# A change to a kernel

A Trainium2 kernel in raw Bass. Each change is traced through the code before it is run; then its result is given, and at the end why.

## The inputs

From the reference program:

~~~python
kernel_name = 'mk_metaformer_d2_conv_nhwc128_5f3189'
~~~

The reference program's inputs, by name, type and shape:

~~~text
x: float32 [64, 56, 56, 128]
L0_conv_qkv_weight: float32 [384, 128]
L0_conv_qkv_bias: float32 [384]
L0_conv_proj_weight: float32 [128, 128]
L0_conv_proj_bias: float32 [128]
L0_conv_rel_bias_table: float32 [169, 4]
L0_ffn_W: float32 [128, 128]
L0_ffn_V: float32 [128, 128]
L0_ffn_gamma: float32 [128]
L0_ffn_beta: float32 [128]
L1_conv_Wf: float32 [128, 128]
L1_conv_bf: float32 [128]
L1_conv_Wi: float32 [128, 128]
L1_conv_bi: float32 [128]
L1_conv_Wd: float32 [128, 128]
L1_conv_bd: float32 [128]
L1_conv_A_real: float32 [64, 7, 7]
L1_conv_A_imag: float32 [64, 7, 7]
L1_conv_B_real: float32 [64, 7, 7]
L1_conv_B_imag: float32 [64, 7, 7]
L1_ffn_gate_w: float32 [64, 128]
L1_ffn_gate_b: float32 [64]
L1_ffn_weight1: float32 [64, 129, 512]
L1_ffn_weight2: float32 [64, 513, 128]
~~~

## The kernel

This version passes the check below. Parts that the changes do not touch are left out, as marked.

~~~python
from contextlib import ExitStack
import numpy as np
import concourse.bass as bass
from concourse import mybir
ALU = mybir.AluOpType
ACT = mybir.ActivationFunctionType
AX = mybir.AxisListType
F32 = mybir.dt.float32
BF16 = mybir.dt.bfloat16
P = 128
C = 128
H = W = 56
S = H * W
T = 2 * W
NT = S // T
GT = 4
NG = NT // GT
# ... lines 18 to 22 left out
HD = C // NH
E = 64
HID = 512
OS = 8
TOPK = 8
class Image:
    def __init__(self, idx, half, par):
        self.idx, self.half, self.par = idx, half, par
    def step(self, n):
        idx, par = self.idx + n, (self.par + n) % 2
        half = self.half + (n - par + self.par) // 2
        return Image(idx, half, par)
def wait(eng, sem, value):
    if isinstance(value, int) and value <= 0:
        return
    eng.wait_ge(sem, value)
# ... lines 39 to 51 stand in the diff
                    x1_d, xh_d, gram):
    sems = []
    with ExitStack() as ctx:
        def sb(name, shape, dt=F32):
            return ctx.enter_context(nc.sbuf_tensor(name, shape, dt))
        def ps(name, shape):
            return ctx.enter_context(nc.psum_tensor(name, shape, F32))
        def sem(name):
            s = nc.alloc_semaphore(name)
            sems.append(s)
            return s
# ... lines 63 to 89 left out
        nhalf = sb("nhalf", [T, GT])
        epst = sb("epst", [T, 2, GT])
        st = sb("st", [T, GT, 6])
        mean = [sb(f"mean{i}", [T, GT]) for i in range(2)]
        var = [sb(f"var{i}", [T, GT]) for i in range(2)]
        tmp = sb("tmp", [T, 2, GT])
        rst = [sb(f"rst{i}", [T, GT]) for i in range(2)]
# ... lines 97 to 105 left out
        pG = pO[:, 0, 264:264 + C + 1]
# ... lines 107 to 113 left out
        st_d = sem("st_d"); mo_d = sem("mo_d"); mo2_d = sem("mo2_d"); ag_d = sem("ag_d"); ep_d = sem("ep_d"); rs_d = sem("rs_d"); xn_d = sem("xn_d")
# ... lines 115 to 123 left out
        g_ps = sem("g_ps"); g_sb = sem("g_sb"); g_z = sem("g_z")
        N_CST = 9
        ORDER = [1, 2, 3, 4, 5, 0, 6]
        PROJ = {0: [0, 1], 1: [2], 2: [3], 3: [4], 4: [5], 5: [6]}
# ... lines 128 to 223 left out
        def _(dve):
# ... lines 225 to 240 left out
            rows = ident[0:T, 0:T].rearrange("p (r w) -> p r w", r=2)
# ... lines 242 to 344 left out
        def _(act):
# ... lines 346 to 358 left out
            def evacuate_qk(g, par):
                act.wait_ge(q_ps, g + 1)
                wait(act, s_ps, g - 1)
                act.activation(QT[par][:, 0:NW * L], pX[:, 0:NW * L], ACT.Identity, bias=qsb[:, 0:1],
                               scale=float(HD) ** -0.5).then_inc(q_sb, 1)
# ... lines 364 to 409 left out
        def _(pe):
# ... lines 411 to 461 left out
            def turn_x(n, k, g):
                pe.wait_ge(xn_d, n.idx * NG + k + 1)
# ... lines 464 to 486 left out
            def body(m, prev, main, nxt):
                n, q = m.step(1), m.step(-1)
                g0 = m.idx * NW
                for wi in range(NW):
# ... lines 491 to 506 left out
                    first = isinstance(m.idx, int) and m.idx == 0
                    older = (main and not (first and wi == 0)) or (prev and wi == 0)
                    if older:
                        done = (m.idx - 1) * NG + (PROJ[min(wi - 1, 5)][-1] + 1 if wi else 0)
                        wait(pe, x1_sb, done)
# ... lines 512 to 516 left out
                    if older:
                        wait(pe, g_sb, (m.idx - 1) * UNITS + sum(s <= wi for s in GRAM))
# ... lines 519 to 541 left out
def scan_phase(nc, B, x1_d, xh_d, gram, w_ffnT, v_ffnT, gamma, beta, w_gates, b_gates, dft, kernA, kernB,
               ident_d, ones_d, x3_d):
    NO = B // OS
    SLOTS = 8
    NX = 3
    K = T // SLOTS
    R = K // 2
    N = B * S
    Q = OS // 2
    HC = C // 2
    with ExitStack() as ctx:
        def sb(name, shape, dt=F32):
            return ctx.enter_context(nc.sbuf_tensor("s_" + name, shape, dt))
        def ps(name, shape):
            return ctx.enter_context(nc.psum_tensor("s_" + name, shape, F32))
        def sem(name):
            return ctx.enter_context(nc.semaphore("s_" + name))
        XT = [sb(f"XT{i}", [C, B, T]) for i in range(2)]
        U = [sb(f"U{i}", [C, T, B]) for i in range(2)]
        XQ = [sb(f"XQ{i}", [T, Q, C]) for i in range(2)]
# ... lines 562 to 575 stand in the diff
        sa = sb("sa", [T, HC])
        sc_ = sb("sc_", [T, HC])
        phalf = sb("phalf", [T, HC])
        nhalf = sb("nhalf", [P, C])
        epst = sb("epst", [T, OS])
        eps8 = sb("eps8", [T, HC])
        D = sb("D", [P, T])
        kern = sb("kern", [P, 4 * HC])
# ... lines 584 to 589 left out
        ident = sb("ident", [P, P])
        st = sb("st", [T, OS, 6])
        mean = sb("mean", [T, OS])
        var = sb("var", [T, OS])
# ... lines 594 to 600 stand in the diff
        pN = ps("pN", [P, 512])
        pG = [ps(f"pG{i}", [P, 512]) for i in range(3)]
        cst = sem("cst"); ini = sem("ini"); dch = sem("dch"); pch = sem("pch"); mmc = sem("mmc")
        b3d = sem("b3d"); bres_d = sem("bres_d"); ready = sem("ready"); splt = sem("splt")
        xq_ld = [sem(f"xq_ld{i}") for i in range(2)]
        x2_ld = [sem(f"x2_ld{i}") for i in range(NX)]
        x3_st = sem("x3_st")
        d_ld = sem("d_ld"); d_ps = sem("d_ps")
# ... lines 609 to 625 stand in the diff
        onesm = XNT[:].rearrange("p a b -> p (a b)")[:, 2 * C:3 * C]
        gam = XNT[:].rearrange("p a b -> p (a b)")[:, 3 * C:4 * C]
        bet = XNT[:].rearrange("p a b -> p (a b)")[:, 4 * C:5 * C]
# ... lines 629 to 644 left out
        def math_octet(j, s, conv, late):
            if s == 0:
                return ((j.idx - 1) * NO - 1, 1, j.par, late and NO == SLOTS)
            return ((j.idx - 1) * NO + s - 1, (s - 1) % 2, (j.par + 1) % 2, conv and s <= NO)
        @block.sync
        def _(sp):
            for dst, src in ((wg[:], w_gates), (ident[:], ident_d), (wt, w_ffnT), (vt, v_ffnT), (onesm, ones_d),
                             (gam, gamma.rearrange("(a c) -> a c", a=1).broadcast_to([P, C])),
# ... lines 653 to 656 left out
            for i, kd in enumerate((kernA, kernB)):
                re, im = kd[0], kd[1]
                o = 2 * HC * i
                sp.dma_start(kern[0:L, o:o + HC], re).then_inc(cst, 16)
                sp.dma_start(kern[0:L, o + HC:o + 2 * HC], im).then_inc(cst, 16)
                sp.dma_start(kern[64:64 + L, o:o + HC], im).then_inc(cst, 16)
                sp.dma_start(kern[64:64 + L, o + HC:o + 2 * HC], re).then_inc(cst, 16)
            sp.wait_ge(splt, 5)
            for i in range(3):
                sp.dma_start(b3[i:i + 1, :], bhi[:, i, :]).then_inc(b3d, 16)
            def tokens(dram, b0, n, c):
                return dram[b0:b0 + n, bass.ds(c * T, T), :].rearrange("b t c -> t b c")
            def load_x1(c, s):
                if s:
                    last = s - NX if s >= NX else max(x for x in range(NO) if x % NX == s % NX) - NO
                    wait(sp, dv, (c.idx * NO + last + 1) * NV)
                sp.dma_start(X2[s % NX][:], tokens(x1_d, OS * s, OS, c.idx)).then_inc(x2_ld[s % NX], 16)
            def body(j, prep, scan, conv, late):
                n, c = j.step(1), j.step(-1)
                for s in range(SLOTS):
                    if prep and s < NO:
                        for a in range(2):
                            o = n.idx * NO + s
                            wait(sp, xt_ps, o * 2 + a - 1)
                            sp.dma_start(XQ[a][:], tokens(xh_d, OS * s + Q * a, Q, n.idx)).then_inc(xq_ld[a], 16)
                    if conv and s + 1 < NO:
                        load_x1(c, s + 1)
                    o, par, cpar, there = math_octet(j, s, conv, late)
                    if there:
                        sp.wait_ge(dv, o * NV + NV)
                    if scan and s == 1:
                        sp.dma_start(D[:], dft[bass.ds(j.idx, 1), :, :].rearrange("a p t -> p (a t)")).then_inc(d_ld, 16)
# ... lines 689 to 695 stand in the diff
            sp.wait_ge(x3_st, NT * NO * 16)
        @block.gpsimd
        def _(pool):
            pool.memset(kern[:], 0.0).then_inc(ini, 1)
            pool.memset(nhalf[:], -0.5)
            pool.memset(epst[:], 1e-6)
            pool.memset(twentieth[:], 0.05)
            pool.memset(eps8[:], 1e-8)
# ... lines 704 to 710 stand in the diff
            pool.wait_ge(b3d, 48)
            def body(j, prep, scan, conv, late):
                c = j.step(-1)
                for s in range(SLOTS):
                    if scan and s == SLOTS - 2:
                        pool.wait_ge(raw_d, j.idx + 1)
                        wait(pool, bx_d, (j.idx - 1) * NO)
                        pb = par_b[j.par]
                        pool.tensor_tensor(pb[:, 0:HC], raw[:, 2 * HC:3 * HC], twentieth[:], ALU.mult)
                        pool.tensor_scalar(pb[:, HC:2 * HC], raw[:, 2 * HC:3 * HC], 0.05, None, ALU.mult)
                        pool.tensor_scalar(pb[:, 2 * HC:3 * HC], raw[:, 3 * HC:4 * HC], -0.05, None, ALU.mult)
                        pool.tensor_scalar(pb[:, 3 * HC:4 * HC], raw[:, 3 * HC:4 * HC], 0.05, None,
                                           ALU.mult).then_inc(pb_d, 1)
                        pool.wait_ge(pr_d, j.idx * 3 + 3)
                        pool.tensor_tensor(sa[:], sa[:], eps8[:], ALU.add).then_inc(pm_d, 1)
                        pool.wait_ge(pm_d, j.idx + 1)
                        pool.tensor_tensor(sa[:], sa[:], phalf[:], ALU.pow).then_inc(mag_d, 1)
# ... lines 728 to 737 stand in the diff
            dve.wait_ge(cst, 16 * 16)
            dve.tensor_scalar(brow[:, 0:C], brow[:, 0:C], 2.0, None, ALU.add).then_inc(splt, 1)
            dve.wait_ge(splt, 1)
            dve.tensor_copy(bhi[:, 0, :], brow).then_inc(splt, 1)
            dve.wait_ge(splt, 2)
            dve.tensor_tensor(bres[:, 0, :], brow, bhi[:, 0, :], ALU.subtract).then_inc(bres_d, 1)
            dve.wait_ge(bres_d, 1)
            dve.tensor_copy(bhi[:, 1, :], bres[:, 0, :]).then_inc(splt, 1)
            dve.wait_ge(splt, 3)
            dve.tensor_tensor(bres[:, 1, :], bres[:, 0, :], bhi[:, 1, :], ALU.subtract).then_inc(splt, 1)
            dve.wait_ge(splt, 4)
            dve.tensor_copy(bhi[:, 2, :], bres[:, 1, :]).then_inc(splt, 1)
            for i in range(2):
                o = 2 * HC * i + HC
                w = dve.tensor_scalar(kern[64:P, o:o + HC], kern[64:P, o:o + HC], -1.0, None, ALU.mult)
            w.then_inc(ready, 1)
            dve.tensor_scalar(mb, gram[:, C:C + 1].broadcast_to([P, C]), 1.0 / N, None, ALU.mult).then_inc(dch, 1)
            dve.wait_ge(mmc, 1)
            dve.scalar_tensor_tensor(ee, pG[0][:, 0:C], 1.0 / N, wt, ALU.mult, ALU.mult).then_inc(dch, 1)
            dve.wait_ge(mmc, 2)
            dve.tensor_copy(fld[0], pG[1][:, 0:C]).then_inc(dch, 1)
# ... lines 759 to 762 left out
            dve.scalar_tensor_tensor(fld[3], pG[2][:, 0:C], 1e-5, fld[1], ALU.add, ALU.subtract).then_inc(dch, 1)
            dve.wait_ge(pch, 2)
# ... lines 765 to 770 left out
            dve.tensor_tensor(fld[0], bet, fld[0], ALU.subtract).then_inc(dch, 1)
# ... lines 772 to 775 left out
            dve.tensor_tensor(fld[0], fld[0], ident[:], ALU.mult).then_inc(dch, 1)
            dve.wait_ge(dch, 12)
            dve.tensor_reduce(zb[:], fld[0], AX.X, ALU.add).then_inc(dch, 1)
# ... lines 779 to 795 stand in the diff
                    if scan and s == SLOTS - 2:
                        dve.wait_ge(d_ps, j.idx + 1)
                        wait(dve, pa_d, j.idx * 8)
                        wait(dve, pb_d, j.idx)
                        dve.tensor_copy(raw[:], pN[0:T, 0:4 * HC]).then_inc(raw_d, 1)
                        dve.wait_ge(raw_d, j.idx + 1)
                        dve.tensor_tensor(sa[:], raw[:, 0:HC], raw[:, 0:HC], ALU.mult).then_inc(pr_d, 1)
                        dve.tensor_tensor(sc_[:], raw[:, HC:2 * HC], raw[:, HC:2 * HC], ALU.mult).then_inc(pr_d, 1)
                        dve.wait_ge(pr_d, j.idx * 3 + 2)
# ... lines 805 to 811 stand in the diff
                    def did(w):
# ... lines 813 to 828 stand in the diff
                        dve.wait_ge(x2_ld[s % NX], (c.idx * len(range(s % NX, NO, NX)) + s // NX + 1) * 16)
                    for a_ in range(2):
                        if conv and s < NO:
                            dve.wait_ge(y_ps, oc * 2 + a_ + 1)
                            v = x2[:, Q * a_:Q * a_ + Q, :]
# ... lines 834 to 844 stand in the diff
                        for i in range(OS):
                            w = dve.bn_stats(st[:, i, :], x2[:, i, :])
# ... lines 847 to 919 stand in the diff
                        pa = par_a[j.par]
                        wait(dve, wp_d, (j.idx - 1) * NO)
                        dve.tensor_scalar(sa[:], sa[:], 1e-8, None, ALU.add).then_inc(pa_d, 1)
                        dve.wait_ge(pa_d, b0 + 1)
                        dve.reciprocal(sa[:], sa[:]).then_inc(pa_d, 1)
                        dve.wait_ge(pa_d, b0 + 2)
                        dve.scalar_tensor_tensor(sa[:], sc_[:], 1.0, sa[:], ALU.add, ALU.mult).then_inc(pa_d, 1)
                        dve.wait_ge(pa_d, b0 + 3)
                        k = 0.95 / 4
                        dve.scalar_tensor_tensor(pa[:, 0:HC], raw[:, 0:HC], k, sa[:], ALU.mult, ALU.mult)
                        dve.scalar_tensor_tensor(pa[:, HC:C], raw[:, 0:HC], k, sa[:], ALU.mult, ALU.mult)
                        dve.scalar_tensor_tensor(pa[:, C:3 * HC], raw[:, HC:C], -k, sa[:], ALU.mult, ALU.mult)
                        dve.scalar_tensor_tensor(pa[:, 3 * HC:4 * HC], raw[:, HC:C], k, sa[:], ALU.mult,
                                                 ALU.mult).then_inc(pa_d, 1)
                        dve.wait_ge(pa_d, b0 + 4)
# ... lines 935 to 941 stand in the diff
        def _(act):
# ... lines 943 to 950 stand in the diff
                    o, par, cpar, there = math_octet(j, s, conv, late)
                    oc = c.idx * NO + s
                    conv_s = conv and s < NO
                    def needs(k):
                        act.wait_ge(dv, o * NV + k)
                    for k in range(K):
                        if scan:
                            t = K * s + k
                            if t == 0:
                                wait(act, y_ps, c.idx * NO * 2)
                            act.wait_ge(z_ps, j.idx * T + t + 1)
                            act.activation(U[j.par][:, t, :], pW[t // R % 2][:, B * (t % R):B * (t % R) + B], ACT.Tanh,
                                           bias=zb[:, 0:1], scale=0.5).then_inc(u_sb, 1)
                        if prep and s < NO and k in (2, 4):
                            a = k // 2 - 1
                            act.wait_ge(xt_ps, (n.idx * NO + s) * 2 + a + 1)
# ... lines 967 to 1015 stand in the diff
        def _(pe):
            pe.wait_ge(cst, 16 * 16)
            pe.wait_ge(b3d, 48)
            pe.wait_ge(dch, 1)
            pe.matmul(pG[0][:, 0:C], gram[:, 0:C], wt, start=True, stop=True).then_inc(mmc, 1)
            pe.matmul(pG[1][:, 0:C], mb, wt, start=True, stop=True).then_inc(mmc, 1)
            pe.wait_ge(dch, 2)
            pe.matmul(pG[2][:, 0:C], onesm, ee, start=True, stop=True).then_inc(mmc, 1)
# ... lines 1024 to 1026 left out
            pe.wait_ge(pch, 1)
            pe.wait_ge(dch, 14)
            def inputs(j, r):
                if r == 0:
                    pe.wait_ge(xt_sb, (j.idx + 1) * NO * 2)
# ... lines 1032 to 1034 left out
            def turn_u(c, s, a):
                wait(pe, x2_d, (c.idx * NO + s) * 2 + a)
                for i in range(Q):
                    w = pe.transpose(pY[0:T, C * i:C * i + C], U[c.par][:, :, OS * s + Q * a + i], ident[:])
                w.then_inc(y_ps, 1)
            def body(j, prep, scan, conv, late):
# ... lines 1041 to 1043 left out
                for s in range(SLOTS):
                    oc = c.idx * NO + s
                    conv_s = conv and s < NO
                    for k in range(K):
# ... lines 1048 to 1055 left out
                        if scan and s == SLOTS - 2 and k == 0:
                            pe.wait_ge(d_ld, j.idx * 16 + 16)
                            if conv_s:
                                pe.wait_ge(n_sb, oc * 2)
                            pe.matmul(pN[0:T, 0:4 * HC], D[:], kern[:], start=True, stop=True).then_inc(d_ps, 1)
# ... lines 1061 to 1063 left out
                        if conv_s and k == 1:
                            turn_u(c, s, 1)
                        if conv and s + 1 < NO and k == K - 2:
                            turn_u(c, s + 1, 0)
                        if prep and s < NO and k in (1, 3):
                            a = k // 2
                            o = n.idx * NO + s
                            pe.wait_ge(xq_ld[a], o * 16 + 16)
                            wait(pe, xt_sb, o * 2 + a)
                            if conv:
                                wait(pe, n_sb, oc * 2)
                            for i in range(Q):
# ... lines 1076 to 1088 stand in the diff
                        if conv_s and k >= K - OS:
                            for i in (k - (K - OS),):
                                if i % Q == 0:
                                    pe.wait_ge(n_sb, oc * 2 + i // Q + 1)
                                wait(pe, g_sb, oc * OS + max(i - 2, 0))
                                pe.matmul(pG[i % 3][0:T, 0:3 * C], XNT[:, i, :], wg[:], start=True, stop=False,
                                          skip_group_check=True)
                                pe.matmul(pG[i % 3][0:T, 0:3 * C], ones3[:], b3[:], start=False, stop=True,
                                          skip_group_check=True).then_inc(g_ps, 1)
            chunks(body, pe)
def expert_phase(nc, B, x3_d, gate_wT, gate_b, w1, b1, w2, ident_d, ones_d, wm_d, po_d, ox_d, out):
    NP = B // 2
    G = GT * T
    with ExitStack() as ctx:
        def sb(name, shape, dt=F32):
            return ctx.enter_context(nc.sbuf_tensor("e_" + name, shape, dt))
        def ps(name, shape):
            return ctx.enter_context(nc.psum_tensor("e_" + name, shape, F32))
        def sem(name):
            return ctx.enter_context(nc.semaphore("e_" + name))
        def pairs(body, eng):
# ... lines 1110 to 1121 left out
        with ExitStack() as rt:
            def sb(name, shape, dt=F32):
                return rt.enter_context(nc.sbuf_tensor("r_" + name, shape, dt))
            def ps(name, shape):
                return rt.enter_context(nc.psum_tensor("r_" + name, shape, F32))
            def sem(name):
                return rt.enter_context(nc.semaphore("r_" + name))
# ... lines 1129 to 1140 left out
            st = sb("st", [T, NT, 6])
            mean = [sb(f"mean{o}", [T, NT]) for o in range(2)]
            var = [sb(f"var{o}", [T, NT]) for o in range(2)]
            tmp = sb("tmp", [T, NT])
            rst = [sb(f"rst{o}", [T, NT]) for o in range(2)]
            nhalf = sb("nhalf", [T, NT])
# ... lines 1147 to 1153 left out
            st_d = sem("st_d"); mo_d = sem("mo_d"); ag_d = sem("ag_d"); ep_d = sem("ep_d"); rs_d = sem("rs_d"); xn_d = sem("xn_d")
# ... lines 1155 to 1186 left out
            def _(pool):
                pool.memset(epst[:], 1e-5)
                pool.memset(nhalf[:], -0.5).then_inc(ini, 1)
                pool.wait_ge(ini, 1)
                def body(m, one, two):
                    if one:
                        for o in range(2):
                            b = m.idx * 2 + o
                            pool.wait_ge(ag_d, b + 1)
# ... lines 1196 to 1258 left out
            def _(act):
                act.wait_ge(cst, 80)
                def body(m, one, two):
# ... lines 1262 to 1271 left out
                    if one:
                        for k in range(NG):
# ... lines 1274 to 1280 left out
                            act.activation(Lg[m.par][:, G * k:G * k + G], pL[k % 2][:, 0:G], ACT.Identity,
                                           bias=gb[:, 0:1]).then_inc(l_sb, 1)
# ... lines 1283 to 1321 left out
        with ExitStack() as ex:
            def sb(name, shape, dt=F32):
                return ex.enter_context(nc.sbuf_tensor("x_" + name, shape, dt))
            def ps(name, shape):
                return ex.enter_context(nc.psum_tensor("x_" + name, shape, F32))
            def sem(name):
                return ex.enter_context(nc.semaphore("x_" + name))
            PO = sb("PO", [C, B, E])
            W1 = [sb(f"W1{p}", [C, HID]) for p in range(2)]
            W2 = [sb(f"W2{p}", [P, NH4, C]) for p in range(2)]
# ... lines 1332 to 1388 left out
            def _(act):
                def body(m, one, two):
                    if one:
                        act.wait_ge(h_ps, m.idx + 1)
                        wait(act, z_ps, m.idx - 1)
                        for k in range(NH4):
                            w = act.activation(Hs[m.par][:, k, :], pH[m.par][:, B * k:B * k + B], ACT.Gelu,
                                               bias=B1[m.par][:, k:k + 1])
# ... lines 1397 to 1418 left out
            def sb(name, shape, dt=F32):
                return sc.enter_context(nc.sbuf_tensor("c_" + name, shape, dt))
            def ps(name, shape):
                return sc.enter_context(nc.psum_tensor("c_" + name, shape, F32))
            def sem(name):
                return sc.enter_context(nc.semaphore("c_" + name))
# ... lines 1425 to 1518 left out
def kernel(**inputs):
# ... lines 1520 to 1541 left out
    B = g["x"].shape[0]
# ... lines 1543 to 1554 left out
~~~

## The check

Each version is built for the chip and then run in the instruction-level simulator with its race detector on. The run must end, and the outputs must be finite and agree with the reference within bounds. A version can fail by a data race, a semaphore race, a deadlock, NaN or inf, wrong values, a read of memory that it has not written, or a refusal by the build. The simulator fills memory that was never written with NaN and refuses most reads of bytes that still belong to an earlier tile. The race detector takes semaphore waits and drains, with what follows from them, as order. Queue order serves between TensorE's matmuls and transposes, except in the row-tile case below; on another engine it does not order a compute instruction's write after an earlier compute instruction's read, whatever the distance. It also counts as data races, when nothing orders them, two engines on one PSUM bank and 32-partition quadrant, reads included; two matmuls from different row tiles of one tiling mode into one bank and quadrant; and two Pool instructions in which different Q7 cores both read or both write the same 16 partitions, the cores being counted from each operand's start partition. A wait on an engine's compute instruction covers its earlier compute instructions. Most reads of SBUF or PSUM bytes last written under another tensor's name are refused, padding included.

## Change 1, to the kernel above

~~~diff
--- before.py
+++ after.py
@@ -39,13 +39,13 @@
 def tokens_of(dram, b):
     return dram[bass.ds(b, 1)].rearrange("a (n r) w c -> (a r w) n c", r=2)
 PIECES = 1
-def moments(dve, halves, mean, var, tmp, sem, base, done):
+def moments(dve, halves, mean, var, tmp, sem, base, done, sign=0.5):
     dve.tensor_tensor(mean, halves[:, :, 1], halves[:, :, 4], ALU.add)
     dve.tensor_tensor(tmp, halves[:, :, 1], halves[:, :, 4], ALU.subtract)
     dve.tensor_tensor(var, halves[:, :, 2], halves[:, :, 5], ALU.add).then_inc(sem, 1)
     dve.wait_ge(sem, base + 1)
     dve.scalar_tensor_tensor(tmp, tmp, 0.25, tmp, ALU.mult, ALU.mult)
-    dve.tensor_scalar(mean, mean, 0.5, None, ALU.mult).then_inc(sem, 1)
+    dve.tensor_scalar(mean, mean, sign, None, ALU.mult).then_inc(sem, 1)
     dve.wait_ge(sem, base + 2)
     dve.scalar_tensor_tensor(var, var, 1.0 / C, tmp, ALU.mult, ALU.add).then_inc(done, 1)
 def attention_phase(nc, B, x, w_qkvT, qkv_bias, w_projT, proj_bias, rel_table, mask, ident_d, ones_d,
@@ -562,14 +562,15 @@
         X2 = [sb(f"X2{i}", [T, OS, C]) for i in range(NX)]
         XN = sb("XN", [T, OS, C])
         XNT = sb("XNT", [C, OS, T])
-        TG = [sb(f"TG{i}", [T, OS, 2 * C]) for i in range(2)]
-        Z = sb("Z", [T, OS, C])
-        Dl = sb("Dl", [T, OS, C])
-        BX = sb("BX", [T, OS, C])
-        W2 = sb("W2", [T, OS, C])
-        Wv = sb("Wv", [T, OS, C])
-        IN = sb("IN", [T, OS, C])
-        half = {n: sb(n, [T, OS, HC]) for n in ("t0", "d0", "t1", "d1", "t2", "d2", "q0", "q1", "q2")}
+        TG = [sb(f"TG{i}", [T, 4, OS, HC]) for i in range(2)]
+        Z = sb("Z", [T, 2, OS, HC])
+        Dl = sb("Dl", [T, 2, OS, HC])
+        BX = sb("BX", [T, 2, OS, HC])
+        W2 = sb("W2", [T, 2, OS, HC])
+        Wv = sb("Wv", [T, 2, OS, HC])
+        IN = sb("IN", [T, 2, OS, HC])
+        half = {n: sb(n, [T, OS, HC]) for n in ("d0", "t1", "d1", "t2", "d2")}
+        pairs = {n: sb(n, [T, 2, OS, HC]) for n in ("f0", "f1")}
         par_a = [sb(f"par_a{i}", [T, 5 * HC]) for i in range(2)]
         par_b = [sb(f"par_b{i}", [T, 4 * HC]) for i in range(2)]
         raw = sb("raw", [T, 4 * HC])
@@ -594,7 +595,8 @@
         tmp = sb("tmp", [T, OS])
         twentieth = sb("twentieth", [T, HC])
         rst = sb("rst", [T, OS])
-        cols = sb("cols", [P, 2])
+        nmr = sb("nmr", [T, OS])
+        cols = sb("cols", [P, 3])
         pW = [ps(f"pW{i}", [C, 512]) for i in range(2)]
         pX = ps("pX", [P, 512])
         pY = ps("pY", [P, 512])
@@ -609,17 +611,17 @@
         xt_ps = sem("xt_ps"); xt_sb = sem("xt_sb")
         w_ps = sem("w_ps"); z_ps = sem("z_ps"); u_sb = sem("u_sb")
         y_ps = sem("y_ps"); x2_d = sem("x2_d"); st_d = sem("st_d"); mo_d = sem("mo_d"); ag_d = sem("ag_d"); ep_d = sem("ep_d")
-        rs_d = sem("rs_d"); xn_d = sem("xn_d"); n_ps = sem("n_ps"); n_sb = sem("n_sb")
+        rs_d = sem("rs_d"); pw_d = sem("pw_d"); xn_d = sem("xn_d"); n_ps = sem("n_ps"); n_sb = sem("n_sb")
         g_ps = sem("g_ps"); g_sb = sem("g_sb"); sp_d = sem("sp_d")
         raw_d = sem("raw_d"); pr_d = sem("pr_d"); mag_d = sem("mag_d"); th_d = sem("th_d"); pa_d = sem("pa_d")
         pb_d = sem("pb_d"); pm_d = sem("pm_d")
         bp = sem("bp"); bx_d = sem("bx_d"); wp_d = sem("wp_d"); wv_d = sem("wv_d")
         dv = sem("dv"); am = sem("am")
-        NV = 28
-        NA = 8
-        brow = Z[0:1, :, :].rearrange("p a b -> p (a b)")[:, 0:3 * C]
-        bres = Wv[0:1, :, :].rearrange("p a b -> p (a b)")[:, 0:6 * C].rearrange("p (a b) -> p a b", a=2)
-        bhi = W2[0:1, :, :].rearrange("p a b -> p (a b)")[:, 0:9 * HC].bitcast(BF16).rearrange("p (a b) -> p a b", a=3)
+        NV = 24
+        NA = 7
+        brow = Z[0:1].rearrange("p a b c -> p (a b c)")[:, 0:3 * C]
+        bres = Wv[0:1].rearrange("p a b c -> p (a b c)")[:, 0:6 * C].rearrange("p (a b) -> p a b", a=2)
+        bhi = W2[0:1].rearrange("p a b c -> p (a b c)")[:, 0:9 * HC].bitcast(BF16).rearrange("p (a b) -> p a b", a=3)
         block = ctx.enter_context(nc.Block())
         wt = XNT[:].rearrange("p a b -> p (a b)")[:, 0:C]
         vt = XNT[:].rearrange("p a b -> p (a b)")[:, C:2 * C]
@@ -689,7 +691,7 @@
                     if there:
                         t_, b_ = (c.idx * T - T, OS * (NO - 1)) if s == 0 else (c.idx * T, OS * (s - 1))
                         sp.dma_start(x3_d[b_:b_ + OS, bass.ds(t_, T), :].rearrange("b t c -> t b c"),
-                                     Wv[:]).then_inc(x3_st, 16)
+                                     IN[:].rearrange("t r b c -> t (r b c)").rearrange("t (b c) -> t b c", b=OS)).then_inc(x3_st, 16)
                     if scan and s == SLOTS - 1:
                         load_x1(j, 0)
             chunks(body, sp)
@@ -704,7 +706,8 @@
             pool.memset(phalf[:], 0.5)
             pool.memset(ones3[:], 1.0)
             pool.memset(cols[:, 0:1], 1.0)
-            pool.memset(cols[:, 1:2], 0.5).then_inc(pch, 1)
+            pool.memset(cols[:, 1:2], 0.5)
+            pool.memset(cols[:, 2:3], -0.5).then_inc(pch, 1)
             pool.wait_ge(pch, 1)
             pool.wait_ge(dch, 5)
             pool.tensor_tensor(fld[4], fld[3], nhalf[:, 0:C], ALU.pow).then_inc(pch, 1)
@@ -728,10 +731,12 @@
                     if conv and s < NO:
                         o = c.idx * NO + s
                         pool.wait_ge(ag_d, o + 1)
-                        wait(pool, xn_d, o)
+                        wait(pool, xn_d, o * 2)
                         pool.tensor_tensor(rst[:], var[:], epst[:, 0:OS], ALU.add).then_inc(ep_d, 1)
                         pool.wait_ge(ep_d, o + 1)
-                        pool.tensor_tensor(rst[:], rst[:], nhalf[0:T, 0:OS], ALU.pow).then_inc(rs_d, 1)
+                        pool.tensor_tensor(rst[:], rst[:], nhalf[0:T, 0:OS], ALU.pow).then_inc(pw_d, 1)
+                        pool.wait_ge(pw_d, o + 1)
+                        pool.tensor_tensor(nmr[:], mean[:], rst[:], ALU.mult).then_inc(rs_d, 1)
             chunks(body, pool)
         @block.vector
         def _(dve):
@@ -779,17 +784,18 @@
             dve.wait_ge(dch, 13)
             dve.tensor_scalar(zb[:], zb[:], 0.5, None, ALU.mult).then_inc(dch, 1)
             dve.memset(U[1][:, T - 1, :], -1.0).then_inc(ready, 1)
-            t0, d0, t1, d1, t2, d2, q0, q1, q2, c1, c2 = (half[n][:] for n in (
-                "t0", "d0", "t1", "d1", "t2", "d2", "q0", "q1", "q2", "q2", "t2"))
+            d0, t1, d1, t2, d2 = (half[n][:] for n in ("d0", "t1", "d1", "t2", "d2"))
+            f0, f1 = pairs["f0"][:], pairs["f1"][:]
+            t0 = f0[:, 1]
             def turned_by(out, of, coef, part_sem, sem_, n):
-                dve.tensor_tensor(out[:], of[:], coef[:, 0:C].unsqueeze(1).broadcast_to([T, OS, C]), ALU.mult)
-                for r in range(2):
-                    w = dve.tensor_tensor(W2[:, :, HC * r:HC * r + HC], of[:, :, HC * (1 - r):HC * (1 - r) + HC],
-                                          coef[:, C + HC * r:C + HC * r + HC].unsqueeze(1).broadcast_to([T, OS, HC]),
-                                          ALU.mult)
-                w.then_inc(part_sem, 1)
+                def by(first):
+                    return coef[:, first:first + C].rearrange("t (r c) -> t r c", r=2).unsqueeze(2).broadcast_to([T, 2, OS, HC])
+                dve.tensor_tensor(out[:], of, by(0), ALU.mult)
+                dve.tensor_tensor(W2[:], of[:, ::-1], by(C), ALU.mult).then_inc(part_sem, 1)
                 dve.wait_ge(part_sem, n + 1)
-                dve.tensor_tensor(out[:], out[:], W2[:], ALU.add).then_inc(sem_, 1)
+                dve.tensor_tensor(flat(out), flat(out), flat(W2), ALU.add).then_inc(sem_, 1)
+            def flat(v):
+                return v[:].rearrange("t r b c -> t (r b c)")
             def body(j, prep, scan, conv, late):
                 c = j.step(-1)
                 for s in range(SLOTS):
@@ -805,7 +811,7 @@
                         dve.tensor_tensor(sa[:], sa[:], sc_[:], ALU.add).then_inc(pr_d, 1)
                     o, par, cpar, there = math_octet(j, s, conv, late)
                     tg = TG[par]
-                    tfr, tfi, tf, ti = tg[:, :, 0:HC], tg[:, :, HC:C], tg[:, :, 0:C], tg[:, :, C:2 * C]
+                    tfr, tfi, tf, ti = tg[:, 0], tg[:, 1], tg[:, 0:2], tg[:, 2:4]
                     a = par_a[cpar]
                     ar = a[:, 0:HC].unsqueeze(1).broadcast_to([T, OS, HC])
                     a2 = a[:, 4 * HC:5 * HC].unsqueeze(1).broadcast_to([T, OS, HC])
@@ -813,16 +819,14 @@
                         w.then_inc(dv, 1)
                     def after(n, o=o):
                         dve.wait_ge(dv, o * NV + n)
+                    def both(v):
+                        return v.rearrange("t b c -> t (b c)").unsqueeze(1).broadcast_to([T, 2, OS * HC])
+                    def rows(v):
+                        return v.rearrange("t r b c -> t r (b c)")
                     if there:
                         dve.wait_ge(g_sb, o * OS + OS)
                         wait(dve, dv, o * NV)
                         wait(dve, am, o * NA)
-                        did(dve.tensor_tensor(t0, tfr, tfi, ALU.add))
-                        did(dve.scalar_tensor_tensor(d0, tfi, 1.0, a2, ALU.add, ALU.mult))
-                        after(1)
-                        did(dve.scalar_tensor_tensor(t0, t0, 2.0, ar, ALU.add, ALU.mult))
-                        after(2)
-                        did(dve.scalar_tensor_tensor(d0, tfr, 1.0, d0, ALU.add, ALU.mult))
                     if conv and s < NO:
                         oc = c.idx * NO + s
                         x2 = X2[s % NX]
@@ -834,11 +838,8 @@
                             dve.scalar_tensor_tensor(v, pY[0:T, :].rearrange("t (b c) -> t b c", b=Q), 0.5, v,
                                                      ALU.mult, ALU.add).then_inc(x2_d, 1)
                         if there and a_ == 0:
-                            dve.wait_ge(sp_d, o * 3 + 3)
-                            did(dve.scalar_tensor_tensor(Dl[:], Z[:], 0.0, Dl[:], ALU.max, ALU.add))
-                        if there and a_ == 1:
-                            after(5)
-                            did(dve.scalar_tensor_tensor(Dl[:], ti, 1.0, Dl[:], ALU.add, ALU.mult))
+                            did(dve.tensor_tensor(t0, tfr, tfi, ALU.add))
+                            did(dve.scalar_tensor_tensor(d0, tfi, 1.0, a2, ALU.add, ALU.mult))
                     if conv and s < NO:
                         dve.wait_ge(x2_d, oc * 2 + 2)
                         wait(dve, ag_d, oc)
@@ -847,73 +848,62 @@
                         w.then_inc(st_d, 1)
                         dve.wait_ge(st_d, oc + 1)
                         wait(dve, rs_d, oc)
-                        wait(dve, xn_d, oc)
-                        moments(dve, st, mean[:], var[:], tmp[:], mo_d, oc * 2, ag_d)
+                        moments(dve, st, mean[:], var[:], tmp[:], mo_d, oc * 2, ag_d, -0.5)
                     if there:
+                        after(1)
+                        did(dve.scalar_tensor_tensor(t0, t0, 2.0, ar, ALU.add, ALU.mult))
+                        after(2)
+                        did(dve.scalar_tensor_tensor(d0, tfr, 1.0, d0, ALU.add, ALU.mult))
+                        dve.wait_ge(sp_d, o * 2 + 2)
+                        did(dve.scalar_tensor_tensor(flat(Dl), flat(Dl), 88.0, flat(Z), ALU.min, ALU.max))
+                        after(5)
+                        did(dve.scalar_tensor_tensor(flat(Dl), ti.rearrange("t r b c -> t (r b c)"), 1.0, flat(Dl), ALU.add, ALU.mult))
                         after(6)
                         dve.wait_ge(bx_d, o + 1)
                         wait(dve, wv_d, o)
-                        did(dve.tensor_tensor(IN[:], Dl[:], BX[:], ALU.mult))
+                        wait(dve, x3_st, o * 16)
+                        did(dve.tensor_tensor(flat(IN), flat(Dl), flat(BX), ALU.mult))
+                        after(7)
+                        turned_by(Wv, IN[:], a, wp_d, wv_d, o)
                         dve.wait_ge(am, o * NA + 3)
-                        did(dve.scalar_tensor_tensor(t1, d0, -2.0, t1, ALU.mult, ALU.add))
-                        after(7)
-                        wait(dve, x3_st, o * 16)
-                        turned_by(Wv, IN, a, wp_d, wv_d, o)
+                        did(dve.scalar_tensor_tensor(t1, d0, -2.0, t1, ALU.mult, ALU.subtract))
                     if conv and s < NO:
-                        dve.wait_ge(rs_d, oc + 1)
-                        wait(dve, bx_d, oc)
-                        wait(dve, n_ps, oc * 2)
-                        for i in range(OS):
-                            w = dve.tensor_scalar(XN[:, i, :], x2[:, i, :], mean[:, i:i + 1], rst[:, i:i + 1],
-                                                  ALU.subtract, ALU.mult)
-                        w.then_inc(xn_d, 1)
-                        dve.wait_ge(xn_d, oc + 1)
+                        dve.wait_ge(xn_d, oc * 2 + 2)
+                        wait(dve, wv_d, oc)
                         if s == 0:
                             dve.wait_ge(pb_d, c.idx + 1)
-                        turned_by(BX, XN, par_b[c.par], bp, bx_d, oc)
+                        turned_by(BX, XN[:].rearrange("t b (r c) -> t r b c", r=2), par_b[c.par], bp, bx_d, oc)
                     if there:
                         dve.wait_ge(am, o * NA + 6)
-                        did(dve.scalar_tensor_tensor(t2, d1, -2.0, t2, ALU.mult, ALU.add))
-                    if there:
-                        did(dve.scalar_tensor_tensor(q1, q1, -0.25, d1, ALU.add, ALU.subtract))
-                        did(dve.scalar_tensor_tensor(d1, t1, 1.0, d1, ALU.add, ALU.mult))
-                        after(9)
+                        did(dve.scalar_tensor_tensor(t2, d1, 2.0, t2, ALU.mult, ALU.subtract))
+                        did(dve.scalar_tensor_tensor(f1[:, 0], f1[:, 0], -0.25, d1, ALU.add, ALU.subtract))
+                        did(dve.scalar_tensor_tensor(f1[:, 1], t1, -1.0, d1, ALU.add, ALU.mult))
+                        did(dve.scalar_tensor_tensor(f0[:, 0], f0[:, 0], -0.25, d0, ALU.add, ALU.add))
+                        did(dve.scalar_tensor_tensor(t0, t0, 1.0, d0, ALU.add, ALU.mult))
                         dve.wait_ge(am, o * NA + 7)
-                        did(dve.scalar_tensor_tensor(c2, t2, 1.0, d2, ALU.add, ALU.mult))
-                        did(dve.scalar_tensor_tensor(c1, q2, -0.25, d2, ALU.add, ALU.subtract))
-                    if there:
-                        after(13)
-                        did(dve.scalar_tensor_tensor(q1, c1, 1.0, q1, ALU.add, ALU.mult))
-                        after(13)
-                        did(dve.scalar_tensor_tensor(d1, c1, 1.0, d1, ALU.add, ALU.mult))
+                        did(dve.scalar_tensor_tensor(t1, t1, -0.25, d2, ALU.add, ALU.subtract))
+                        did(dve.scalar_tensor_tensor(t2, t2, -1.0, d2, ALU.add, ALU.mult))
                         after(14)
-                        did(dve.scalar_tensor_tensor(q1, q1, 1.0, c2, ALU.add, ALU.subtract))
+                        did(dve.scalar_tensor_tensor(rows(f1), both(t1), 1.0, rows(f1), ALU.add, ALU.mult))
                         after(16)
-                        did(dve.tensor_tensor(c2, c2, d1, ALU.add))
-                        did(dve.scalar_tensor_tensor(q0, q0, -0.25, d0, ALU.add, ALU.subtract))
-                        did(dve.scalar_tensor_tensor(d0, t0, 1.0, d0, ALU.add, ALU.mult))
+                        did(dve.tensor_tensor(rows(f1), rows(f1), both(t2), ALU.add))
+                        after(17)
+                        did(dve.scalar_tensor_tensor(rows(f0), both(f1[:, 0]), 1.0, rows(f0), ALU.add, ALU.mult))
+                        dve.wait_ge(wv_d, o + 1)
+                        did(dve.scalar_tensor_tensor(flat(Wv), tf.rearrange("t r b c -> t (r b c)"), 1.0, flat(Wv), ALU.add, ALU.mult))
                         after(18)
-                        did(dve.tensor_tensor(q0, q1, q0, ALU.mult))
-                        after(19)
-                        did(dve.tensor_tensor(d0, q1, d0, ALU.mult))
+                        did(dve.tensor_tensor(rows(f0), rows(f0), both(f1[:, 1]), ALU.add))
                         after(20)
-                        did(dve.scalar_tensor_tensor(q0, q0, 1.0, c2, ALU.add, ALU.subtract))
+                        did(dve.scalar_tensor_tensor(rows(Wv[:]), both(f0[:, 0]), 1.0, rows(Wv[:]), ALU.add,
+                                                     ALU.mult))
+                        did(dve.scalar_tensor_tensor(rows(IN[:]), both(f0[:, 1]), 1.0, rows(IN[:]), ALU.add,
+                                                     ALU.mult))
                         after(22)
-                        did(dve.tensor_tensor(c2, c2, d0, ALU.add))
-                        dve.wait_ge(wv_d, o + 1)
-                        did(dve.scalar_tensor_tensor(Wv[:], tf, 1.0, Wv[:], ALU.add, ALU.mult))
-                        after(24)
-                        def both(v):
-                            return v.unsqueeze(2).broadcast_to([T, OS, 2, HC])
-                        def split(v):
-                            return v.rearrange("t b (r c) -> t b r c", r=2)
-                        did(dve.tensor_tensor(split(Wv[:]), split(Wv[:]), both(q0), ALU.mult))
-                        dve.wait_ge(am, o * NA + 8)
-                        did(dve.tensor_tensor(split(IN[:]), split(IN[:]), both(t1), ALU.mult))
-                        after(26)
-                        did(dve.tensor_tensor(Wv[:], Wv[:], IN[:], ALU.add))
-                        after(27)
-                        did(dve.scalar_tensor_tensor(Wv[:], X2[((s or NO) - 1) % NX][:], 0.5, Wv[:], ALU.add, ALU.add))
+                        did(dve.scalar_tensor_tensor(flat(Wv), flat(Wv), 0.5, flat(IN), ALU.add, ALU.add))
+                        after(23)
+                        did(dve.tensor_tensor(flat(IN).rearrange("t (b r c) -> t b r c", b=OS, r=2),
+                                              X2[((s or NO) - 1) % NX][:].rearrange("t b (r c) -> t b r c", r=2),
+                                              Wv[:].rearrange("t r b c -> t b r c"), ALU.add))
                     if scan and s == SLOTS - 2:
                         dve.wait_ge(th_d, j.idx + 1)
                         b0 = j.idx * 8
@@ -935,7 +925,7 @@
                         dve.tensor_tensor(sa[:], pa[:, 0:HC], pa[:, 0:HC], ALU.mult).then_inc(pa_d, 1)
                         dve.tensor_tensor(sc_[:], pa[:, 3 * HC:4 * HC], pa[:, 3 * HC:4 * HC], ALU.mult).then_inc(pa_d, 1)
                         dve.wait_ge(pa_d, b0 + 6)
-                        dve.tensor_tensor(pa[:, 4 * HC:5 * HC], sa[:], sc_[:], ALU.add).then_inc(pa_d, 2)
+                        dve.scalar_tensor_tensor(pa[:, 4 * HC:5 * HC], sa[:], -1.0, sc_[:], ALU.mult, ALU.subtract).then_inc(pa_d, 2)
                         dve.wait_ge(pa_d, b0 + 8)
             chunks(body, dve)
         @block.scalar
@@ -943,8 +933,9 @@
             act.wait_ge(ready, 2)
             act.wait_ge(dch, 14)
             act.wait_ge(pch, 1)
-            t0, d0, t1, d1, t2, d2, q0, q1, q2, c1, c2 = (half[n][:] for n in (
-                "t0", "d0", "t1", "d1", "t2", "d2", "q0", "q1", "q2", "q2", "t2"))
+            d0, t1, d1, t2, d2 = (half[n][:] for n in ("d0", "t1", "d1", "t2", "d2"))
+            f0, f1 = pairs["f0"][:], pairs["f1"][:]
+            t0 = f0[:, 1]
             def body(j, prep, scan, conv, late):
                 n, c = j.step(1), j.step(-1)
                 for s in range(SLOTS):
@@ -967,49 +958,52 @@
                             wait(act, w_ps, j.idx * (T // R))
                             act.copy(XT[n.par][:, OS * s + Q * a:OS * s + Q * a + Q, :].rearrange("c b t -> c (b t)"),
                                      pX[:, 0:Q * T]).then_inc(xt_sb, 1)
-                        if there and k == 1:
-                            needs(3)
+                        if conv_s and k in (4, 5):
+                            if k == 4:
+                                act.wait_ge(rs_d, oc + 1)
+                                wait(act, bx_d, oc)
+                                wait(act, n_ps, oc * 2)
+                            for i in range(Q * (k - 4), Q * (k - 3)):
+                                w = act.activation(XN[:, i, :], X2[s % NX][:, i, :], ACT.Identity, bias=nmr[:, i:i + 1],
+                                                   scale=rst[:, i:i + 1])
+                            w.then_inc(xn_d, 1)
+                        if there and k == 3:
+                            needs(4)
                             act.activation(t1, t0, ACT.Square).then_inc(am, 1)
-                            act.activation(q0, t0, ACT.Square, bias=cols[0:T, 1:2]).then_inc(am, 1)
-                        if there and k == 1:
-                            needs(4)
+                            act.activation(f0[:, 0], t0, ACT.Square, bias=cols[0:T, 1:2]).then_inc(am, 1)
+                        if there and k == 4:
                             act.activation(d1, d0, ACT.Square).then_inc(am, 1)
-                        if there and k == 2:
+                        if there and k == 6:
                             act.wait_ge(am, o * NA + 3)
                             act.activation(d2, d1, ACT.Square).then_inc(am, 1)
                         if scan and s == SLOTS - 2 and k == 3:
                             act.wait_ge(mag_d, j.idx + 1)
                             act.activation(sc_[:], sa[:], ACT.Tanh, scale=0.5).then_inc(th_d, 1)
-                        if there and k == 5:
-                            needs(8)
-                            act.activation(q1, t1, ACT.Square, bias=cols[0:T, 1:2]).then_inc(am, 1)
-                            act.activation(t2, t1, ACT.Square).then_inc(am, 1)
                         if conv_s and k == 5:
                             for a, bank in enumerate((pN, pX)):
                                 act.wait_ge(n_ps, oc * 2 + a + 1)
                                 wait(act, g_ps, oc * OS)
                                 act.copy(XNT[:, Q * a:Q * a + Q, :].rearrange("c b t -> c (b t)"),
                                          bank[:, 0:Q * T]).then_inc(n_sb, 1)
-                        if there and k == 6:
-                            needs(9)
-                            act.activation(q2, t2, ACT.Square, bias=cols[0:T, 1:2]).then_inc(am, 1)
-                        if there and k == K - 1:
-                            needs(23)
-                            act.activation(t1, c2, ACT.Identity, bias=cols[0:T, 0:1], scale=-1.0).then_inc(am, 1)
+                        if there and k == 7:
+                            needs(8)
+                            act.activation(f1[:, 0], t1, ACT.Square, bias=cols[0:T, 2:3]).then_inc(am, 1)
+                            act.activation(t2, t1, ACT.Square).then_inc(am, 1)
+                        if there and k == 9:
+                            needs(11)
+                            act.activation(t1, t2, ACT.Square, bias=cols[0:T, 2:3]).then_inc(am, 1)
                         if conv_s and k > K - OS:
                             for i in range(k - (K - OS) - 1, OS if k == K - 1 else k - (K - OS)):
                                 act.wait_ge(g_ps, oc * OS + i + 1)
                                 if i == 0:
                                     wait(act, dv, (oc - 1) * NV)
                                     wait(act, dv, (oc - 1) * NV + 7)
-                                act.activation(TG[s % 2][:, i, :], pG[i % 3][0:T, 0:2 * C], ACT.Tanh, scale=0.5)
-                                act.copy(Z[:, i, :], pG[i % 3][0:T, 2 * C:3 * C]).then_inc(g_sb, 1)
+                                act.activation(TG[s % 2][:, :, i, :], pG[i % 3][0:T, 0:2 * C].rearrange("t (r c) -> t r c", r=4), ACT.Tanh, scale=0.5)
+                                act.copy(Z[:, :, i, :], pG[i % 3][0:T, 2 * C:3 * C].rearrange("t (r c) -> t r c", r=2)).then_inc(g_sb, 1)
                     if conv_s:
                         act.wait_ge(g_sb, oc * OS + OS)
-                        act.activation(Dl[:], Z[:], ACT.Abs).then_inc(sp_d, 1)
-                        act.wait_ge(sp_d, oc * 3 + 1)
-                        act.activation(Dl[:], Dl[:], ACT.Exp, scale=-1.0).then_inc(sp_d, 1)
-                        act.wait_ge(sp_d, oc * 3 + 2)
+                        act.activation(Dl[:], Z[:], ACT.Exp).then_inc(sp_d, 1)
+                        act.wait_ge(sp_d, oc * 2 + 1)
                         act.activation(Dl[:], Dl[:], ACT.Ln, bias=cols[0:T, 0:1]).then_inc(sp_d, 1)
             chunks(body, act)
         @block.tensor
@@ -1076,13 +1070,13 @@
                                 w = pe.transpose(pX[:, T * i:T * i + T], XQ[a][:, i, :], ident[0:T, 0:T])
                             w.then_inc(xt_ps, 1)
                         if conv_s and k == 5:
-                            pe.wait_ge(xn_d, oc + 1)
                             if scan and s == SLOTS - 2:
                                 pe.wait_ge(raw_d, j.idx + 1)
                             if prep:
                                 pe.wait_ge(xt_sb, (n.idx * NO + s) * 2 + 2)
                             wait(pe, n_sb, oc * 2)
                             for a, bank in enumerate((pN, pX)):
+                                pe.wait_ge(xn_d, oc * 2 + a + 1)
                                 for i in range(Q):
                                     w = pe.transpose(bank[:, T * i:T * i + T], XN[:, Q * a + i, :], ident[0:T, 0:T])
                                 w.then_inc(n_ps, 1)
~~~

### Trace

1. The hunks, in order.
   - `moments` gains `sign=0.5`, which replaces the mean multiplier.
   - TG, Z, Dl, BX, W2, Wv and IN become channel-half-major. The nine `half` tiles become five, plus `pairs` f0 and f1.
   - `nmr` is added and `cols` has a third column.
   - `pw_d` is added, NV goes 28→24, NA goes 8→7, and the brow/bres/bhi views are rewritten.
   - The SP store reads IN instead of Wv.
   - Pool sets `cols[:, 2:3]` to -0.5 and computes `nmr`, with `xn_d` counted twice per octet.
   - DVE gets a new `turned_by`, reordered arithmetic and a negated |a|² parameter.
   - ACT writes XN, the squares move to other k, and softplus takes two steps.
   - PE waits on `xn_d` per half.

2. Space. Nine halves of 8*64*4 = 2048 B make 18432 B. Now 5*2048 + 2*4096 = 18432 B. Growth is 32 B for nmr and 4 B for cols, which is negligible. bres needs 768 of 1024 floats and bhi needs 576, so the views fit.

3. Does NV match the `did` calls? In order: 1 t0, 2 d0, 3 t0, 4 d0, 5 and 6 Dl, 7 IN, 8 t1, 9 t2, 10 f1[0], 11 f1[1], 12 f0[0], 13 t0, 14 t1, 15 t2, 16 f1, 17 f1, 18 f0, 19 Wv, 20 f0, 21 Wv, 22 IN, 23 Wv, 24 IN. That is 24. `am` counts t1, f0[0], d1, d2, f1[0], t2, t1, which is 7. `sp_d` has two increments, and the waits use `oc * 2 + 1` and `o * 2 + 2`. All agree.

4. Arithmetic. Old D = |a|²(1+tfr)(1+tfi). The parameter is now `sa*-1 - sc_`, so d0 = -D.
   - t1 = -2*d0 - t0² = 2D - t0², the negative of the old t1. f1[0] = (t1-0.5)² is the old q1, and d1 = D² is unchanged.
   - t2 = 2*d1 - t1² is the negative of the old t2. f1[1] = (t1-1)*d1 is the old d1 negated.
   - f0[0] = q0-0.25+d0 is the old value, and t0 = (t0+1)*d0 is the old d0 negated.
   - t1 = (t2-0.5)²-0.25-d2 is c1, and t2 = (t2-1)*d2 is -c2.
   - 16 and 17 give f1[0] = q1(c1+1)-c2, with its 1 added in 18, and f1[1] = -(c2+d1).
   - 18 and 20 give f0[0]+1 = the old q0 and f0[1]+1 = 1-c2, the old t1. Steps 21 to 24 then apply the old formula, 0.5 and X2 included. Signs close.

5. Softplus. ACT gives ln(1+exp(z)), and DVE takes `min 88` then `max` Z. In exact arithmetic, for z at or below 88 this is softplus. Above about 88.7 exp would be inf. Z is a projection of a normalised row, so such a z is unlikely, though the weights are not printed.

6. Normalisation. `sign=-0.5` gives mean = -μ. Pool waits `ag_d`, computes rst, waits `pw_d` o+1, then nmr = -μ*rst. ACT computes rst*x+nmr, which is right. DVE rewrites mean only after `wait(dve, rs_d, oc)`, which covers Pool's read. Pool rewrites rst and nmr only after `wait(pool, xn_d, o * 2)`, which covers ACT's reads. The removed DVE `xn_d` wait guarded DVE reads that no longer exist.

7. XN and X2. At k=4 ACT waits `rs_d` oc+1 (which follows `x2_d`, bn_stats and moments), `bx_d` oc and `n_ps` oc*2. These cover both readers of the old XN. PE waits oc*2+1 then oc*2+2, matching the two increments. Can SP reload X2 under ACT's read? The reload waits for the octet's full `dv`, and DVE waited `xn_d` oc*2+2 in the slot before that count. Closed.

8. The Trainium skill's Vector page says a same-engine read-after-write needs a semaphore, so each DVE hazard is walked.
   - `turned_by(Wv)`: `after(7)` covers IN. W2 was last read by BX's add, covered by `bx_d` o+1. Old Wv reads are covered by `dv` o*NV.
   - `turned_by(BX)`: `wait(dve, wv_d, oc)` with o = oc-1 covers W2, and BX's read in 7 is behind `after(7)`.
   - 11 reads t1 from 8. `am` 6 follows ACT's `needs(8)`, so it is ordered.
   - ACT overwrites t1 at k=9 after `needs(11)`, hence after that read. 14 and 15 wait `am` 7.
   - 16 follows 14, 17 follows 16 (so 15), 18 follows 17, 20 follows 18, 21 and 22 follow 20 (so 19), 23 follows 22, and 24 follows 23. IN's turned reads end before `wv_d` o+1.

9. IN and the store. 7 overwrites IN after `wait(dve, x3_st, o * 16)`, when exactly o stores have been issued, so the count cannot be filled early. 24 writes in flat (b r c) order and SP reads that same order after `dv` o*NV+NV. Closed.

10. Z, Dl and TG rewritten by ACT. At k=7, i=0, it waits `dv` (oc-1)*24+7. Z is last read in 5 and Dl in 7. TG of octet oc-2 was finished at (oc-1)*24. For oc=0 both values are negative, and the waits are skipped with nothing to protect.

11. Deadlock, middle slot s=3. DVE needs `y_ps`, which PE gives at k=1. ACT's first new stop is k=3, `needs(4)`, which DVE reaches after moments. At k=4 ACT waits Pool's `rs_d`, which needs `ag_d` and the previous octet's `xn_d`, and then writes d1. DVE's 8 needs `am` 3, then DVE needs `xn_d` oc*2+2 from ACT at k=5. ACT's `n_ps` wait at k=5 needs PE at k=5, whose `xt_sb` came at ACT k=4. ACT k=7 needs 8. DVE's 9 needs `am` 6 from k=7, and ACT k=9 needs 11. No cycle. In slot 6, `raw`, `pr_d` and `mag_d` come before DVE's long section, so ACT's k=3 tanh and Pool's rstd follow. In the last slot 0 (late) there is no conv, and the same chain runs without `xn_d`.

12. PSUM banks. ACT's XN writes go SBUF to SBUF. PE writes pN and pX after `n_sb`, `raw_d` and `xt_sb`, and ACT reads them after `n_ps`. Splitting the wait changes no bank order.

13. Operand forms. scalar_tensor_tensor operands are flattened to at most two free dimensions, while tensor_tensor uses three, as the old `split` form did. `of[:, ::-1]` has a negative free step. The SBUF page measured VectorE reads with a backward step, so the hardware takes it, and with r reversed the coefficients match the old loop. Whether the AP slicer accepts it is not shown by the printed lines. ACT reading rst as scale and nmr as bias, both [112,1], is legal.

14. Setup. The last cols memset carries `pch` 1, covering the earlier ones. bhi's DMA reads of W2 precede the first `turned_by`, because DVE waits `y_ps` from PE, which waited `b3d` 48. The aliases of `fld` are left out, so nothing rests on them.

15. Weighing. No fault is found. The riskiest new access is ACT's XN write, which reads nmr, rst and X2, and it is closed by `act.wait_ge(rs_d, oc + 1)` with `wait(pool, xn_d, o * 2)`. Residual doubt is the reversed slice and exp overflow. The forecast is a pass.

Verdict before the run: it passes the check (chance of passing: 85 in 100).

### Result

The version passed the check. It also gave the right result on a Trainium2 chip.

## Why change 1 passed

A near version failed with a data race:

~~~text
RaceCondition: Single-core race (core 0)
WRITE(s_W2) without proper synchronization with prior op READ(s_W2) which is DVE instruction #17071, but this WRITE is only synchronized with DVE instructions through #17070.
Prior Instruction I-14781 : DVE TensorTensor wait:S[s_wp_d]>=1 out=[dt.float32@s_Wv_set:[[1024, 112], [1, 1024]]] in=[dt.float32@s_Wv_set:[[1024, 112], [1, 1024]], dt.float32@s_W2_set:[[1024, 112], [1, 1024]]] op=AluOpType.add  update:S[s_wv_d]++1
[cut]
~~~

From that version to this one:

~~~diff
--- before.py
+++ after.py
@@ -870,4 +870,5 @@
                     if conv and s < NO:
                         dve.wait_ge(xn_d, oc * 2 + 2)
+                        wait(dve, wv_d, oc)
                         if s == 0:
                             dve.wait_ge(pb_d, c.idx + 1)
~~~

`turned_by` uses one scratch tile, W2, for both the Wv and the BX product. Its last step, `dve.tensor_tensor(flat(out), flat(out), flat(W2), ALU.add).then_inc(sem_, 1)`, reads W2. The next call rewrites W2 on the same engine. By the check's stated rule, DVE queue order does not order a write after an earlier read.

Before the change, DVE wrote XN itself, after the Wv call. `dve.wait_ge(xn_d, oc + 1)` therefore waited on a later DVE instruction and covered the Wv add too. The change moves XN to ACT. `dve.wait_ge(xn_d, oc * 2 + 2)` then waits for ACT instructions, which do not wait for that add. `wait(dve, wv_d, oc)` restores the order: with o = oc-1, `wv_d` reaches oc only when the add has completed.

The near version differs only by lacking that line. Its message names the reader, I-14781, as the add with `wait:S[s_wp_d]>=1` and `update:S[s_wv_d]++1`, so o = 0. The unordered writer is not printed. It is likely BX's W2 multiply for oc = 1. DVE was synchronised only through #17070, and the reader is #17071. #17070 is likely the W2 multiply that raises `wp_d`.

In the other direction, `dve.wait_ge(bx_d, o + 1)` orders BX's add before Wv's multiply.

The trace in hindsight. Step 8 decided it: `wait(dve, wv_d, oc)` with o = oc-1 covers the W2 read. Step 6 holds for the wait it names as removed, `wait(dve, xn_d, oc)` before `moments`: the DVE reads of mean that it guarded no longer exist. The trace did not say that the other one, `dve.wait_ge(xn_d, oc + 1)`, which now counts ACT instructions, also ordered the Wv add's read of W2 before BX's write. That read still exists, and the near version raced on it. The riskiest access named in step 15 was ACT's XN write; the near version broke at W2.

The run settles that the slice `of[:, ::-1]` is accepted by the build and gives right values. It also settles that `Exp` stayed harmless on the tested inputs; larger z is not run. The left-out `fld` lines caused no failure.

To carry over. When a producer moves from one engine to another, check which reads on the old engine its semaphore wait also covered, especially of a scratch tile such as W2 that two calls share, and look for a wait that replaces it.
